# A change to a kernel

A Trainium2 kernel in raw Bass. Each change is traced through the code before it is run; then its result is given, and at the end why.

## The reference

~~~python
import numpy as np
import jax
import jax.numpy as jnp
def _softmax(x, axis=-1):
    return jax.nn.softmax(x, axis=axis)
def _gelu(x):
    return jax.nn.gelu(x, approximate=True)
def _silu(x):
    return jax.nn.silu(x)
def _sigmoid(x):
    return jax.nn.sigmoid(x)
def _layernorm(x, axis=-1, eps=1e-05):
    m = jnp.mean(x, axis=axis, keepdims=True)
    v = jnp.var(x, axis=axis, keepdims=True)
    return (x - m) / jnp.sqrt(v + eps)
def _scatter_add(tgt, idx, src, axis=0):
    return tgt.at[idx].add(src)
def _segment_sum(src, seg, n):
    return jax.ops.segment_sum(src, seg, n)
kernel_name = 'mk_cond_resid_d1_seqx_r8_a8d91d'
def setup_inputs(seed: int=0):
    np.random.seed(seed)
    _w = jnp.asarray
    def _rec_inputs():
        import jax
        import jax.numpy as jnp
        _rk = jax.random.key(seed)
        x = -0.000125 + 0.9999 * jax.random.normal(jax.random.fold_in(_rk, 1), (128, 32, 512), jnp.float32)
        _lenS = 32 - jax.random.randint(jax.random.fold_in(_rk, 7), (128,), 0, max(1, 32 // 4) + 1, jnp.int32)
        _lenS2 = 32 - jax.random.randint(jax.random.fold_in(_rk, 8), (128,), 0, max(1, 32 // 4) + 1, jnp.int32)
        itok_B_3_7 = jax.random.randint(jax.random.fold_in(_rk, 11), (128,), 3, 8, jnp.int32)
        return (x, itok_B_3_7)
    x, itok_B_3_7 = _rec_inputs()
    def _L0_cond_setup():
        import jax, jax.numpy as jnp
        import numpy as np
        MAX_LORAS, OUT, IN = (8, 512, 512)
        B, S = (4, 256)
        key = jax.random.key(seed)
        k1, k2, k3 = jax.random.split(key, 3)
        x = jax.random.normal(k1, (B, S, IN), dtype=jnp.float32)
        weight = jax.random.normal(k2, (MAX_LORAS, OUT, IN), dtype=jnp.float32) * 0.02
        adapter_ids = jax.random.randint(k3, (B,), 0, MAX_LORAS, dtype=jnp.int32)
        return {'x': x, 'weight': weight, 'adapter_ids': adapter_ids}
    _L0_cond_all = _L0_cond_setup()
    _L0_cond_in = {k: v for k, v in _L0_cond_all.items() if k in ('weight',)}
    del _L0_cond_all
    return {'x': x, 'itok_B_3_7': itok_B_3_7, 'L0_cond_weight': _L0_cond_in['weight']}
def reference(x, itok_B_3_7, L0_cond_weight):
    import jax
    import jax.numpy as jnp
    def _L0_cond_ref(x, weight, adapter_ids):
        import jax, jax.numpy as jnp
        import numpy as np
        MAX_LORAS, OUT, IN = (8, 512, 512)
        B, S = (4, 256)
        w = weight[adapter_ids]
        return jnp.einsum('bsi,boi->bso', x, w)
    x = x + _L0_cond_ref(x, L0_cond_weight, itok_B_3_7)
    return x
_drawn_inputs = setup_inputs
def setup_inputs(seed=0):
    import zlib
    import numpy as np
    out = dict(_drawn_inputs(seed))
    spreads = {}
    factors = {}
    for name, (base, spread) in spreads.items():
        noise = np.random.default_rng([zlib.crc32(name.encode()), seed]).standard_normal(out[name].shape)
        drawn = base * np.exp(spread * noise) if base else spread * noise
        out[name] = jnp.asarray(drawn.astype(out[name].dtype))
    for name, factor in factors.items():
        out[name] = (out[name] * factor).astype(out[name].dtype)
    return out
~~~

## The kernel

This version passes the check below. Parts that the changes do not touch are left out, as marked.

~~~python
from contextlib import ExitStack
import numpy as np
import concourse.bass as bass
from concourse import mybir
from concourse.alu_op_type import AluOpType as ALU
# ... lines 6 to 25 stand in the diff
FIRST_KEY = 2048
POOL_TILE = 3
WARM = 2 * P
WARM_UPS = (8, 1, 7, 3, 6)
# ... lines 30 to 36 stand in the diff
def routed_adapter_kernel(nc, x_t, ids, w_t, out):
    f32, f32r, bf16, i32 = (mybir.dt.float32, mybir.dt.float32r, mybir.dt.bfloat16, mybir.dt.int32)
    COPY = mybir.ActivationFunctionType.Copy
    SP_ENGINE, ACT_ENGINE, POOL_ENGINE = mybir.EngineType.SP, mybir.EngineType.Activation, mybir.EngineType.Pool
    out_rows = out.rearrange("b s d -> (b s) d")
    ctx = ExitStack()
    with ctx:
        def sb(name, shape, dt):
            return ctx.enter_context(nc.sbuf_tensor(name, shape, dt))
        def ps(name, shape, dt):
            return ctx.enter_context(nc.psum_tensor(name, shape, dt))
        def sem(name):
            return ctx.enter_context(nc.semaphore(name))
        w_hi = sb("w_hi", [P, ADAPTERS, CHUNKS, D], f32r)
        w_lo = sb("w_lo", [P, ADAPTERS, CHUNKS, D], f32r)
        w_raw = [sb(f"w_raw{n}", [P, CHUNKS, D], f32) for n in range(W_BUFS)]
        x_raw = [sb(f"x_raw{n}", [P, SEQS, CHUNKS, S], f32) for n in range(X_BUFS)]
# ... lines 54 to 66 stand in the diff
        own_weight = sb("own_weight", [P, 2 * ADAPTERS], f32)
        adapter_no = sb("adapter_no", [P, 2 * ADAPTERS], f32)
        ids_row = sb("ids_row", [1, B], i32)
# ... lines 70 to 72 left out
        sum_base = sb("sum_base", [1, 2 * ADAPTERS], bf16)
        least_tiles = sb("least_tiles", [P, ADAPTERS], f32)
        place_no = sb("place_no", [P, SLOTS], f32)
        to_end = sb("to_end", [P, P], bf16)
        row_in_seq = sb("row_in_seq", [P, 1], i32)
        row_base = sb("row_base", [P, 1], f32)
        ids_bf = sb("ids_bf", [1, B], bf16)
# ... lines 80 to 101 stand in the diff
        ids_cast = sem("ids_cast")
        ids_turned = sem("ids_turned")
        constants_ready = sem("constants_ready")
        identity_clean = sem("identity_clean")
        own_ready = sem("own_ready")
        first_found = sem("first_found")
# ... lines 108 to 113 stand in the diff
        rows_ready = sem("rows_ready")
        tables_ready = sem("tables_ready")
        route_step = sem("route_step")
        x_loaded = [sem(f"x_loaded{n}") for n in range(X_BUFS)]
        pool_x_loaded = sem("pool_x_loaded")
        w0_loaded = [sem(f"w0_loaded{c}") for c in range(CHUNKS)]
        w1_loaded = [sem(f"w1_loaded{c}") for c in range(CHUNKS)]
        w_loaded = [sem(f"w_loaded{n}") for n in range(W_BUFS)]
        x0_half_ready = sem("x0_half_ready")
        x_hi_ready = sem("x_hi_ready")
        x_lo_ready = sem("x_lo_ready")
        w0_plus_one = sem("w0_plus_one")
# ... lines 126 to 131 stand in the diff
        tail_stored = sem("tail_stored")
        all_stored = sem("all_stored")
        CONSTANTS = {"from_end": 1, "adapter_no": 2, "own_weight": 4, "earlier": 7, "sum_base": 8, "to_end": 9, "place_no": 10,
                     "least_tiles": 12, "row_in_seq": 13, "identity": 14}
        def load_rank_0(eng, chunks):
            for c in chunks:
                eng.dma_start(w_raw[0][:, c, :], w_t[FIRST_ADAPTER, c, :, 0:D]).then_inc(w0_loaded[c], 16)
# ... lines 139 to 155 left out
        def values_of(engine, table, columns, highest):
            _, values = nc.values_load_multi_w_load_instructions(
                table[0:1, columns], engines=[engine], min_val=0, max_val=highest,
                skip_runtime_bounds_check_because=IN_TABLE)
            return values
# ... lines 161 to 171 stand in the diff
            sp.dma_start(ids_row[:, :], ids.rearrange("(o b) -> o b", o=1)).then_inc(ids_row_loaded, 16)
            load_rank_0(sp, (1, 3))
            def load_tile(t, values):
                n = t % X_BUFS
                if t >= X_BUFS:
                    sp.wait_ge(x_lo_ready, t - X_BUFS + 1)
                for m, b in enumerate(values):
                    load_x(sp, n, m, b)
            def load_pair(t):
                values = values_of(SP_ENGINE, at_of, slice(SEQS * t, SEQS * (t + PAIR)), B)
                for i in range(PAIR):
                    load_tile(t + i, values[SEQS * i:SEQS * i + SEQS])
            sp.wait_ge(first_found, 1)
            first = values_of(SP_ENGINE, first_at, slice(0, FIRST_TILES * SEQS), B)
            load_tile(0, first[0:2])
            load_tile(1, first[SEQS:2 * SEQS])
            sp.wait_ge(seqs_ready, 1)
# ... lines 189 to 213 stand in the diff
            def iota(out_, pattern, base, per_partition):
                nc.gpsimd.iota(out_, pattern, base=base, channel_multiplier=per_partition,
                               allow_small_or_imprecise_dtypes=True).then_inc(constants_ready, 1)
            iota(from_end[:, :], [[-1, B]], B, 0)
            iota(adapter_no[:, :], [[0, 2], [1, ADAPTERS]], 0, 0)
# ... lines 219 to 225 stand in the diff
            nc.gpsimd.memset(sum_base[:, FIRST_ADAPTER:FIRST_ADAPTER + 1], float(FIRST_KEY)).then_inc(constants_ready, 1)
            iota(to_end[:, :], [[0, P]], B, -1)
            iota(place_no[:, :], [[1, SLOTS]], 0, 0)
            nc.gpsimd.memset(least_tiles[:, :], 0.0).then_inc(constants_ready, 1)
            pool.wait_ge(constants_ready, CONSTANTS["least_tiles"] - 1)
            nc.gpsimd.memset(least_tiles[:, FIRST_ADAPTER:FIRST_ADAPTER + 1], float(FIRST_TILES)).then_inc(constants_ready, 1)
            nc.gpsimd.iota(row_in_seq[:, :], [[0, 1]], base=0, channel_multiplier=1).then_inc(constants_ready, 1)
# ... lines 233 to 237 left out
            for c in range(CHUNKS):
                wait_w_loaded(pool, 0, c)
                add_one(nc.gpsimd, 0, slice(c, c + 1)).then_inc(w0_plus_one, 1)
            pool.wait_ge(seqs_ready, 1)
            for m, b in enumerate(values_of(POOL_ENGINE, at_of, slice(POOL_TILE * SEQS, (POOL_TILE + 1) * SEQS), B)):
                load_x(pool, POOL_TILE, m, b, pool_x_loaded)
# ... lines 244 to 249 stand in the diff
                    in_=out_tile[n][:, :], in_offset=None,
                    bounds_check=NO_ROW - 1, oob_is_err=False).then_inc(stored[n], 16)
            for n in range(OUT_BUFS):
                pool.wait_ge(stored[n], 16 * ((TAIL_FROM - 1 - n) // OUT_BUFS + 1))
        @block.scalar
        def _(act):
# ... lines 256 to 272 left out
            def split_x(t):
                if t == POOL_TILE:
                    act.wait_ge(pool_x_loaded, 16 * SEQS)
                else:
                    by_pool = t % X_BUFS == POOL_TILE
                    act.wait_ge(x_loaded[t % X_BUFS], 16 * SEQS * (t // X_BUFS + (not by_pool)))
                if t >= XT_BUFS:
                    act.wait_ge(product_ready, t - XT_BUFS + 1)
                if t == 0:
                    x_hi_part(t, slice(0, CHUNKS // 2)).then_inc(x0_half_ready, 1)
                    x_hi_part(t, slice(CHUNKS // 2, CHUNKS)).then_inc(x_hi_ready, 1)
                else:
                    x_hi_part(t, slice(0, CHUNKS)).then_inc(x_hi_ready, 1)
            def split_weight(j, c):
                if j == 0:
                    act.wait_ge(w0_plus_one, c + 1)
                else:
                    act.wait_ge(w_plus_one, c + 1 if j == 1 else CHUNKS + j - 1)
                nc.scalar.activation(w_hi[:, j, c, :], w_raw[j % W_BUFS][:, c, :], COPY).then_inc(w_hi_ready, 1)
            def copy_out(t):
                n = t % OUT_BUFS
                act.wait_ge(product_ready, t + 1)
# ... lines 295 to 305 stand in the diff
            split_weight(0, 2)
            split_weight(0, 3)
            split_x(1)
            act.wait_ge(ranks_ready, 1)
            second = act.value_load(sorted_key[0:1, 1:2], min_val=0, max_val=MAX_KEY) & (KEY - 1)
            load_rank_1(second, 0)
            split_x(2)
            load_rank_1(second, 1)
# ... lines 314 to 340 stand in the diff
            def link(ins):
# ... lines 342 to 348 stand in the diff
                                           in1=from_end[:, :], op0=ALU.is_equal, op1=ALU.mult).then_inc(route_step, 1)
            nc.vector.tensor_copy(ids_bf[:, :], ids_row[:, :]).then_inc(ids_cast, 1)
            steps[0] += 1
            dve.wait_ge(route_step, steps[0])
            nc.vector.max(first_at[:, :], first_from_end[:, :]).then_inc(first_found, 1)
            dve.wait_ge(constants_ready, CONSTANTS["own_weight"])
            dve.wait_ge(ids_turned, 1)
# ... lines 356 to 382 stand in the diff
            def split_weight(j, c):
                dve.wait_ge(w_hi_ready, j * CHUNKS + c + 1)
                nc.vector.tensor_tensor(w_lo[:, j, c, :], w_raw[j % W_BUFS][:, c, :], w_hi[:, j, c, :].bitcast(f32),
                                        ALU.subtract).then_inc(w_lo_ready, 1)
            def split_x(t):
                dve.wait_ge(x_hi_ready, t + 1)
                nc.vector.tensor_tensor(xt_lo[t % XT_BUFS][:, :, :, :],
                                        x_raw[t % X_BUFS][:, :, :, :].rearrange("p m c r -> p c m r"),
                                        xt_hi[t % XT_BUFS][:, :, :, :].bitcast(f32), ALU.subtract).then_inc(x_lo_ready, 1)
            split_weight(0, 0)
            split_weight(0, 1)
            split_x(0)
            split_weight(0, 2)
            split_weight(0, 3)
# ... lines 397 to 426 stand in the diff
                            wait_w_loaded(dve, j, k)
                            add_one(nc.vector, j, slice(k, k + 1)).then_inc(w_plus_one, 1)
                    elif c == 0:
# ... lines 430 to 445 stand in the diff
            pe.wait_ge(constants_ready, CONSTANTS["to_end"])
            nc.tensor.matmul(sums, ones[0:1, 0:P], sum_base[:, :], start=True, stop=False)
            keep_warm(WARM_UPS[1])
            pe.wait_ge(own_ready, 1)
            nc.tensor.matmul(sums, ones[:, 0:P], own[:, :], start=False, stop=True).then_inc(counts_ready, 1)
# ... lines 451 to 460 stand in the diff
                n, k = t % OUT_BANKS, t % XT_BUFS
                lefts, rights = {"hi": xt_hi, "lo": xt_lo}, {"hi": w_hi, "lo": w_lo}
                def product(left, right, c, start, stop):
                    return nc.tensor.matmul(out_ps[n][:, :], lefts[left][k][:, c, :, :].rearrange("p m r -> p (m r)"),
                                            rights[right][:, bass.ds(rank, 1), c, :].rearrange("p a o -> p (a o)"),
                                            start=start, stop=stop)
                if t == 0:
                    for i, (left, right, c) in enumerate(FIRST_ORDER):
                        if right == "lo":
                            pe.wait_ge(w_lo_ready, c + 1)
                        elif left == "hi":
                            pe.wait_ge(w_hi_ready, c + 1)
                            if c == 0:
                                pe.wait_ge(x0_half_ready, 1)
                            elif c == CHUNKS // 2:
                                pe.wait_ge(x_hi_ready, 1)
                        elif c == 0:
                            pe.wait_ge(x_lo_ready, 1)
                        last = product(left, right, c, i == 0, i == len(FIRST_ORDER) - 1)
                    last.then_inc(product_ready, 1)
# ... lines 481 to 488 stand in the diff
                    product("hi", "hi", c, c == 0, False)
                    product("hi", "lo", c, False, False)
                pe.wait_ge(x_lo_ready, t + 1)
                for c in range(CHUNKS):
                    last = product("lo", "hi", c, False, c == CHUNKS - 1)
# ... lines 494 to 510 stand in the diff
    x = np.asarray(inputs["x"])
    weight = np.asarray(inputs["L0_cond_weight"])
    x_t = np.zeros((B + 1, P, CHUNKS, S), x.dtype)
# ... lines 514 to 524 left out
~~~

## The check

Each version is built for the chip and then run in the instruction-level simulator with its race detector on. The run must end, and the outputs must be finite and agree with the reference within bounds. A version can fail by a data race, a semaphore race, a deadlock, NaN or inf, wrong values, a read of memory that it has not written, or a refusal by the build. The simulator fills memory that was never written with NaN and refuses most reads of bytes that still belong to an earlier tile.

## Change 1, to the kernel above

~~~diff
--- before.py
+++ after.py
@@ -6,20 +6,26 @@
 B, S, D, ADAPTERS = 128, 32, 512, 8
 P = 128
 SEQS = P // S
-MIN_TILES = B // SEQS
+TILES = B // SEQS
 FIRST_TILES = 2
-MAX_TILES = FIRST_TILES + (B + (ADAPTERS - 1) * (SEQS - 1)) // SEQS
-SLOTS = SEQS * MAX_TILES
+LATE_TILE = TILES - ADAPTERS * (SEQS - 1) // SEQS
+PAIR_SEQS = 2
+MAX_PAIRS = 7
+PAIR_BUFS = 2
+PAIRS_AFTER = 29
+SLOTS = B + PAIR_SEQS * MAX_PAIRS
+LATE_SLOT = SEQS * LATE_TILE
+LATE_SLOTS = SLOTS - LATE_SLOT
 CHUNKS = D // P
 W_PITCH = D + 64
 X_BUFS = 10
 XT_BUFS = 4
 W_BUFS = 2
-NEEDED_FROM = (0, 2, 7, 11, 15, 20, 24, 28)
+NEEDED_FROM = (0, 2, 6, 10, 14, 17, 20, 23)
 OUT_BANKS = 4
 OUT_BUFS = 8
 LEAD = XT_BUFS
-TAIL_FROM = 31
+TAIL_FROM = 30
 PAIR = 2
 NEXT_SLOTS = 6 * SEQS
 FIRST_ADAPTER = ADAPTERS - 1
@@ -30,7 +36,11 @@
 FIRST_ORDER = (("hi", "hi", 0), ("hi", "lo", 0), ("hi", "hi", 1), ("hi", "lo", 1), ("hi", "hi", 2), ("lo", "hi", 0),
                ("lo", "hi", 1), ("lo", "hi", 2), ("hi", "lo", 2), ("hi", "hi", 3), ("lo", "hi", 3), ("hi", "lo", 3))
 NO_ROW = B * S
-TAIL_SLOTS = SLOTS - SEQS * TAIL_FROM
+TAIL_SLOT = SEQS * TAIL_FROM
+TAIL_SLOTS = SLOTS - TAIL_SLOT
+TAIL_HALF = (B - TAIL_SLOT) // 2
+BEYOND = 64.0
+LATE_AT = 5
 KEY = ADAPTERS
 MAX_KEY = B * KEY + ADAPTERS - 1 + FIRST_KEY
 IN_TABLE = "the table is written from slots that the program has counted itself, all below this bound"
@@ -54,13 +64,13 @@
         xt_hi = [sb(f"xt_hi{n}", [P, CHUNKS, SEQS, S], f32r) for n in range(XT_BUFS)]
         xt_lo = [sb(f"xt_lo{n}", [P, CHUNKS, SEQS, S], f32r) for n in range(XT_BUFS)]
         out_tile = [sb(f"out_tile{n}", [P, D], f32) for n in range(OUT_BUFS)]
-        row_of = sb("row_of", [P, MAX_TILES], i32)
+        xt_pair = [sb(f"xt_pair{n}", [P, CHUNKS, 2 * PAIR_SEQS, S], f32r) for n in range(PAIR_BUFS)]
+        row_of = sb("row_of", [P, TAIL_FROM], i32)
         at_of = sb("at_of", [1, SLOTS], i32)
         spare = sb("spare", [1, TAIL_SLOTS], f32)
         seq_to = sb("seq_to", [1, TAIL_SLOTS], i32)
-        rank_of_tile = sb("rank_of_tile", [1, MAX_TILES], i32)
-        tile_count = sb("tile_count", [1, 1], i32)
-        tail_count = sb("tail_count", [1, 1], i32)
+        rank_of_tile = sb("rank_of_tile", [1, TILES + MAX_PAIRS], i32)
+        pair_count = sb("pair_count", [1, 1], i32)
         identity = sb("identity", [P, CHUNKS, P], f32)
         earlier = sb("earlier", [P, P], bf16)
         ones = nc.const_aps.tensor(1.0, [P, WARM], bf16)
@@ -80,22 +90,39 @@
         own = sb("own", [P, 2 * ADAPTERS], bf16)
         tiles_i = sb("tiles_i", [P, ADAPTERS], i32)
         sorted_key = sb("sorted_key", [1, ADAPTERS], i32)
-        masked = sb("masked", [P, ADAPTERS], f32)
+        masked = [sb(f"masked{n}", [P, ADAPTERS], f32) for n in range(7)]
+        left_over = sb("left_over", [P, ADAPTERS], f32)
+        is_wide = sb("is_wide", [P, ADAPTERS], f32)
+        is_narrow = sb("is_narrow", [P, ADAPTERS], f32)
         own_key = sb("own_key", [P, 1], f32)
         own_rank = sb("own_rank", [P, 1], f32)
         own_rank_b = sb("own_rank_b", [P, 1], bf16)
         first_tile = sb("first_tile", [P, 1], f32)
         place = sb("place", [P, 1], f32)
+        (own_full, seen, beyond, wide_count, narrow_count, full_count, wide_before, narrow_before, own_wide, wide_end,
+         minus_filled, free_wide, narrow_step, narrow_at, wide_less, late_at, past_full, not_late, late_place, late_slot,
+         pair_base, pairs_narrow) = [
+            sb(name, [P, 1], f32) for name in (
+                "own_full", "seen", "beyond", "wide_count", "narrow_count", "full_count", "wide_before", "narrow_before",
+                "own_wide", "wide_end", "minus_filled", "free_wide", "narrow_step", "narrow_at", "wide_less", "late_at",
+                "past_full", "not_late", "late_place", "late_slot", "pair_base", "pairs_narrow")]
         in_slot = sb("in_slot", [P, SLOTS], bf16)
-        tiles_f = sb("tiles_f", [1, 1], f32)
+        in_late = sb("in_late", [P, LATE_SLOTS], bf16)
         warm = sb("warm", [1, 1], f32)
         out_ps = [ps(f"out_ps{n}", [P, D], f32) for n in range(OUT_BANKS)]
         earlier_ps = ps("earlier_ps", [P, ADAPTERS + 1], f32)
-        slot_ps = ps("slot_ps", [P, SLOTS], f32)
-        rank_ps = ps("rank_ps", [1, MAX_TILES], f32)
-        warm_ps = ps("warm_ps", [P, WARM], f32)
-        count_ps = out_ps[OUT_BANKS - 1]
+        slot_ps = ps("slot_ps", [P, D], f32)
+        count_ps = ps("count_ps", [P, D], f32)
+        warm_ps = ps("warm_ps", [P, D], f32)
+        pair_ps = (warm_ps, count_ps)
+        late_ps = slot_ps[:, D // 2:D // 2 + LATE_SLOTS]
         sums, keys, counts = (count_ps[:, 0:2 * ADAPTERS], count_ps[:, 0:ADAPTERS], count_ps[:, ADAPTERS:2 * ADAPTERS])
+        rank_ps = count_ps[0:1, P:P + LATE_TILE]
+        late_rank_ps = count_ps[0:1, 2 * P:2 * P + LATE_SLOTS]
+        x_pair = [w_raw[0][:, 0, n * PAIR_SEQS * P:(n + 1) * PAIR_SEQS * P].rearrange("p (m c r) -> p m c r", m=PAIR_SEQS, c=CHUNKS)
+                  for n in range(PAIR_BUFS)]
+        pair_rows = PAIR_SEQS * S
+        out_pair = ([w_raw[1][0:pair_rows, c, :] for c in range(CHUNKS)] + [w_raw[0][0:pair_rows, c, :] for c in range(1, CHUNKS)])
         is_own = own[:, ADAPTERS:2 * ADAPTERS]
         ids_ps = earlier_ps[:, ADAPTERS:ADAPTERS + 1]
         ids_row_loaded = sem("ids_row_loaded")
@@ -108,6 +135,8 @@
         earlier_counted = sem("earlier_counted")
         counts_ready = sem("counts_ready")
         ranks_ready = sem("ranks_ready")
+        late_ready = sem("late_ready")
+        late_summed = sem("late_summed")
         slots_ready = sem("slots_ready")
         slots_summed = sem("slots_summed")
         seqs_ready = sem("seqs_ready")
@@ -126,6 +155,12 @@
         w_plus_one = sem("w_plus_one")
         w_hi_ready = sem("w_hi_ready")
         w_lo_ready = sem("w_lo_ready")
+        pair_loaded = [sem(f"pair_loaded{n}") for n in range(PAIR_BUFS)]
+        pair_hi_ready = sem("pair_hi_ready")
+        pair_lo_ready = sem("pair_lo_ready")
+        pair_product_ready = sem("pair_product_ready")
+        pair_half_copied = sem("pair_half_copied")
+        pair_added = sem("pair_added")
         product_ready = sem("product_ready")
         out_copied = sem("out_copied")
         stored = [sem(f"stored{n}") for n in range(OUT_BUFS)]
@@ -161,11 +196,13 @@
         def load_x(eng, n, m, b, loaded=None):
             eng.dma_start(x_raw[n][:, m, :, :], x_t[bass.ds(b, 1), :, :, :].rearrange("b p c r -> (b p) c r")
                           ).then_inc(x_loaded[n] if loaded is None else loaded, 16)
-        def store(eng, n, m, b):
-            eng.dma_start(out[bass.ds(b, 1), :, :].rearrange("b s d -> (b s) d"),
-                          out_tile[n][S * m:S * m + S, :]).then_inc(tail_stored, 16)
-        def conditional(eng, t, tiles):
-            return eng.If(tiles > t)
+        def store(eng, rows, m, b):
+            eng.dma_start(out[bass.ds(b, 1), :, :].rearrange("b s d -> (b s) d"), rows[S * m:S * m + S, :]
+                          ).then_inc(tail_stored, 16)
+        def load_pairs_left(eng):
+            return eng.value_load(pair_count[0:1, 0:1], min_val=0, max_val=MAX_PAIRS)
+        def conditional(eng, u, pairs):
+            return eng.If(pairs > u)
         block = ctx.enter_context(nc.Block())
         @block.sync
         def _(sp):
@@ -189,25 +226,35 @@
             load_tile(2, values_of(SP_ENGINE, at_of, slice(2 * SEQS, 3 * SEQS), B))
             load_pair(4)
             sp.wait_ge(seqs_ready, 2)
-            for t in range(NEXT_SLOTS // SEQS, MIN_TILES, PAIR):
+            for t in range(NEXT_SLOTS // SEQS, LATE_TILE, PAIR):
                 load_pair(t)
             sp.wait_ge(tables_ready, 2)
-            tiles = sp.value_load(tile_count[0:1, 0:1], min_val=MIN_TILES, max_val=MAX_TILES)
-            for t in range(MIN_TILES, MAX_TILES):
-                with conditional(sp, t, tiles):
-                    load_tile(t, values_of(SP_ENGINE, at_of, slice(SEQS * t, SEQS * t + SEQS), B))
-            tail = values_of(SP_ENGINE, seq_to, slice(0, TAIL_SLOTS // 2), B + TAIL_SLOTS - 1)
-            def store_tile(t):
+            for t in range(LATE_TILE, PAIRS_AFTER + 1, PAIR):
+                load_pair(t)
+            pairs = load_pairs_left(sp)
+            def load_narrow(u):
+                k = u % PAIR_BUFS
+                if u >= PAIR_BUFS:
+                    sp.wait_ge(pair_lo_ready, u - PAIR_BUFS + 1)
+                slot = B + PAIR_SEQS * u
+                for m, b in enumerate(values_of(SP_ENGINE, at_of, slice(slot, slot + PAIR_SEQS), B)):
+                    sp.dma_start(x_pair[k][:, m, :, :], x_t[bass.ds(b, 1), :, :, :].rearrange("b p c r -> (b p) c r")
+                                 ).then_inc(pair_loaded[k], 16)
+            sp.wait_ge(w_lo_ready, ADAPTERS * CHUNKS)
+            for u in range(PAIR_BUFS):
+                with conditional(sp, u, pairs):
+                    load_narrow(u)
+            for t in range(PAIRS_AFTER + 1, TILES, PAIR):
+                load_pair(t)
+            for u in range(PAIR_BUFS, MAX_PAIRS):
+                with conditional(sp, u, pairs):
+                    load_narrow(u)
+            tail = values_of(SP_ENGINE, seq_to, slice(0, TAIL_HALF), B + TAIL_SLOTS - 1)
+            for t in range(TAIL_FROM, TILES):
                 sp.wait_ge(out_copied, t + 1)
                 for m in range(2):
-                    store(sp, t % OUT_BUFS, m, tail[2 * (t - TAIL_FROM) + m])
-            for t in range(TAIL_FROM, MIN_TILES):
-                store_tile(t)
-            for t in range(MIN_TILES, MAX_TILES):
-                with conditional(sp, t, tiles):
-                    store_tile(t)
-            tail_tiles = sp.value_load(tail_count[0:1, 0:1], min_val=MIN_TILES - TAIL_FROM, max_val=MAX_TILES - TAIL_FROM)
-            sp.wait_ge(tail_stored, tail_tiles * (16 * SEQS))
+                    store(sp, out_tile[t % OUT_BUFS], m, tail[2 * (t - TAIL_FROM) + m])
+            sp.wait_ge(tail_stored, pairs * (16 * PAIR_SEQS) + 16 * SEQS * (TILES - TAIL_FROM))
             sp.sem_inc(all_stored, 1)
         @block.gpsimd
         def _(pool):
@@ -219,7 +266,7 @@
             nc.gpsimd.memset(own_weight[:, 0:ADAPTERS], float(KEY)).then_inc(constants_ready, 1)
             nc.gpsimd.memset(own_weight[:, ADAPTERS:2 * ADAPTERS], 1.0).then_inc(constants_ready, 1)
             iota(sum_base[:, 0:ADAPTERS], [[1, ADAPTERS]], 0, 0)
-            nc.gpsimd.memset(sum_base[:, ADAPTERS:2 * ADAPTERS], 1.5).then_inc(constants_ready, 1)
+            nc.gpsimd.memset(sum_base[:, ADAPTERS:2 * ADAPTERS], -1.5).then_inc(constants_ready, 1)
             nc.gpsimd.affine_select(out=earlier[:, :], in_=ones[:, 0:P], compare_op=ALU.is_ge, fill=0.0,
                                     base=-1, pattern=[[1, P]], channel_multiplier=-1).then_inc(constants_ready, 1)
             pool.wait_ge(constants_ready, CONSTANTS["earlier"])
@@ -244,6 +291,8 @@
             pool.wait_ge(rows_ready, 1)
             for t in range(TAIL_FROM):
                 n = t % OUT_BUFS
+                if t == LATE_TILE:
+                    pool.wait_ge(rows_ready, 2)
                 pool.wait_ge(out_copied, t + 1)
                 nc.gpsimd.indirect_dma_start(
                     out=out_rows, out_offset=bass.IndirectOffsetOnAxis(ap=row_of[:, t:t + 1], axis=0),
@@ -295,11 +344,22 @@
                 if t >= OUT_BUFS:
                     act.wait_ge(stored[n], 16 * (t // OUT_BUFS))
                 nc.scalar.activation(out_tile[n][:, :], out_ps[t % OUT_BANKS][:, :], COPY).then_inc(out_copied, 1)
-            def copy_out_and_store(t):
-                copy_out(t)
-                act.wait_ge(out_copied, t + 1)
-                for m in range(2):
-                    store(act, t % OUT_BUFS, m + 2, tail[2 * (t - TAIL_FROM) + m])
+            def split_narrow(u):
+                k = u % PAIR_BUFS
+                act.wait_ge(pair_loaded[k], 16 * PAIR_SEQS * (u // PAIR_BUFS + 1))
+                if u >= PAIR_BUFS:
+                    act.wait_ge(pair_product_ready, u - PAIR_BUFS + 1)
+                nc.scalar.activation(xt_pair[k][:, :, 0:PAIR_SEQS, :], x_pair[k].rearrange("p m c r -> p c m r"), COPY
+                                     ).then_inc(pair_hi_ready, 1)
+            def finish_narrow(u):
+                act.wait_ge(pair_product_ready, u + 1)
+                nc.scalar.activation(out_pair[u], pair_ps[u % PAIR_BUFS][pair_rows:2 * pair_rows, :], COPY
+                                     ).then_inc(pair_half_copied, 1)
+                first = 2 * TAIL_HALF + PAIR_SEQS * u
+                ends = values_of(ACT_ENGINE, seq_to, slice(first, first + PAIR_SEQS), B + TAIL_SLOTS - 1)
+                act.wait_ge(pair_added, u + 1)
+                for m, b in enumerate(ends):
+                    store(act, out_pair[u], m, b)
             split_weight(0, 0)
             split_weight(0, 1)
             split_x(0)
@@ -314,27 +374,33 @@
             load_rank_1(second, 2)
             split_x(3)
             load_rank_1(second, 3)
-            for t in range(MIN_TILES - LEAD):
+            for t in range(TILES - LEAD):
                 copy_out(t)
                 split_x(t + LEAD)
+                if t + LEAD == PAIRS_AFTER:
+                    act.wait_ge(tables_ready, 2)
+                    pairs = load_pairs_left(act)
+                    for u in range(PAIR_BUFS):
+                        with conditional(act, u, pairs):
+                            split_narrow(u)
                 for j, c in weight_steps(t):
                     split_weight(j, c)
                 for j in weight_loads(t):
                     load_rank(j)
-            act.wait_ge(tables_ready, 2)
-            tiles = act.value_load(tile_count[0:1, 0:1], min_val=MIN_TILES, max_val=MAX_TILES)
-            tail = values_of(ACT_ENGINE, seq_to, slice(TAIL_SLOTS // 2, TAIL_SLOTS), B + TAIL_SLOTS - 1)
-            for t in range(MIN_TILES - LEAD, MAX_TILES):
-                if t < TAIL_FROM:
-                    copy_out(t)
-                elif t < MIN_TILES:
-                    copy_out_and_store(t)
-                else:
-                    with conditional(act, t, tiles):
-                        copy_out_and_store(t)
-                if t + LEAD < MAX_TILES:
-                    with conditional(act, t + LEAD, tiles):
-                        split_x(t + LEAD)
+            for t in range(TILES - LEAD, TAIL_FROM):
+                copy_out(t)
+            for u in range(MAX_PAIRS):
+                with conditional(act, u, pairs):
+                    finish_narrow(u)
+                if u + PAIR_BUFS < MAX_PAIRS:
+                    with conditional(act, u + PAIR_BUFS, pairs):
+                        split_narrow(u + PAIR_BUFS)
+            tail = values_of(ACT_ENGINE, seq_to, slice(TAIL_HALF, 2 * TAIL_HALF), B + TAIL_SLOTS - 1)
+            for t in range(TAIL_FROM, TILES):
+                copy_out(t)
+                act.wait_ge(out_copied, t + 1)
+                for m in range(2):
+                    store(act, out_tile[t % OUT_BUFS], m + 2, tail[2 * (t - TAIL_FROM) + m])
         @block.vector
         def _(dve):
             steps = [0]
@@ -342,7 +408,7 @@
                 steps[0] += 1
                 ins.then_inc(route_step, 1)
                 dve.wait_ge(route_step, steps[0])
-            first, rest = slice(FIRST_TILES * SEQS, NEXT_SLOTS), slice(NEXT_SLOTS, SLOTS)
+            first, rest = slice(FIRST_TILES * SEQS, NEXT_SLOTS), slice(NEXT_SLOTS, LATE_SLOT)
             dve.wait_ge(constants_ready, CONSTANTS["from_end"])
             dve.wait_ge(ids_row_loaded, 16)
             nc.vector.scalar_tensor_tensor(out=first_from_end[:, :], in0=ids_row[:, :], scalar=float(FIRST_ADAPTER),
@@ -356,27 +422,35 @@
             nc.vector.scalar_tensor_tensor(out=own[:, :], in0=adapter_no[:, :], scalar=ids_ps, in1=own_weight[:, :],
                                            op0=ALU.is_equal, op1=ALU.mult).then_inc(own_ready, 1)
             dve.wait_ge(counts_ready, 1)
-            nc.vector.tensor_tensor_reduce(out=masked[:, :], in0=keys, in1=is_own, scale=1.0,
+            nc.vector.tensor_tensor_reduce(out=masked[0][:, :], in0=keys, in1=is_own, scale=1.0,
                                            scalar=0.0, op0=ALU.mult, op1=ALU.add, accum_out=own_key[:, 0:1]
                                            ).then_inc(route_step, 1)
             dve.wait_ge(constants_ready, CONSTANTS["least_tiles"])
             nc.vector.scalar_tensor_tensor(out=tiles_i[:, :], in0=counts, scalar=1.0 / SEQS, in1=least_tiles[:, :],
                                            op0=ALU.mult, op1=ALU.max).then_inc(route_step, 1)
+            dve.wait_ge(earlier_counted, 1)
+            nc.vector.tensor_tensor_reduce(out=masked[1][:, :], in0=earlier_ps[:, 0:ADAPTERS], in1=is_own,
+                                           scale=1.0 / SEQS, scalar=0.0, op0=ALU.mult, op1=ALU.add,
+                                           accum_out=seen[:, 0:1]).then_inc(route_step, 1)
             steps[0] += 2
             dve.wait_ge(route_step, steps[0])
-            nc.vector.scalar_tensor_tensor(out=masked[:, :], in0=keys, scalar=own_key[:, 0:1], in1=tiles_i[:, :],
+            nc.vector.scalar_tensor_tensor(out=masked[2][:, :], in0=is_own, scalar=1.0, in1=tiles_i[:, :],
+                                           op0=ALU.mult, op1=ALU.mult, accum_out=own_full[:, 0:1]).then_inc(route_step, 1)
+            nc.vector.scalar_tensor_tensor(out=masked[3][:, :], in0=keys, scalar=own_key[:, 0:1], in1=tiles_i[:, :],
                                            op0=ALU.is_gt, op1=ALU.mult, accum_out=first_tile[:, 0:1]
                                            ).then_inc(route_step, 1)
-            steps[0] += 1
+            steps[0] += 2
             dve.wait_ge(route_step, steps[0])
-            dve.wait_ge(earlier_counted, 1)
-            link(nc.vector.tensor_tensor_reduce(out=masked[:, :], in0=earlier_ps[:, 0:ADAPTERS], in1=is_own,
-                                                scale=1.0 / SEQS, scalar=first_tile[:, 0:1], op0=ALU.mult, op1=ALU.add,
-                                                accum_out=place[:, 0:1]))
+            nc.vector.tensor_scalar(beyond[:, :], seen[:, :], own_full[:, 0:1], BEYOND, ALU.is_ge, ALU.mult
+                                    ).then_inc(route_step, 1)
+            steps[0] += 2
+            dve.wait_ge(route_step, steps[0])
+            link(nc.vector.scalar_tensor_tensor(out=place[:, :], in0=seen[:, :], scalar=first_tile[:, 0:1], in1=beyond[:, :],
+                                                op0=ALU.add, op1=ALU.add))
             nc.vector.tensor_scalar(in_slot[:, :], place_no[:, :], 1.0 / SEQS, place[:, 0:1], ALU.mult, ALU.is_equal
                                     ).then_inc(slots_ready, 1)
-            link(nc.vector.tensor_scalar(masked[:, :], keys, own_key[:, 0:1], None, ALU.is_gt))
-            link(nc.vector.tensor_reduce(out=own_rank[:, :], in_=masked[:, :], axis=mybir.AxisListType.X, op=ALU.add))
+            link(nc.vector.tensor_scalar(masked[4][:, :], keys, own_key[:, 0:1], None, ALU.is_gt))
+            link(nc.vector.tensor_reduce(out=own_rank[:, :], in_=masked[4][:, :], axis=mybir.AxisListType.X, op=ALU.add))
             nc.vector.tensor_copy(own_rank_b[:, :], own_rank[:, :]).then_inc(slots_ready, 1)
             dve.wait_ge(slots_summed, 1)
             nc.vector.tensor_copy(at_of[0:1, first], slot_ps[0:1, first]).then_inc(seqs_ready, 1)
@@ -397,30 +471,104 @@
             nc.vector.max(sorted_key[0:1, :], keys[0:1, :]).then_inc(ranks_ready, 1)
             nc.vector.tensor_copy(at_of[0:1, rest], slot_ps[0:1, rest]).then_inc(seqs_ready, 1)
             dve.wait_ge(slots_summed, 2)
-            nc.vector.tensor_copy(rank_of_tile[0:1, :], rank_ps[:, :]).then_inc(tables_ready, 1)
+            nc.vector.tensor_copy(rank_of_tile[0:1, 0:LATE_TILE], rank_ps).then_inc(tables_ready, 1)
             split_x(1)
             link(nc.vector.tensor_scalar(row_in_seq[:, :], row_in_seq[:, :], S - 1, None, ALU.bitwise_and))
             link(nc.vector.tensor_scalar(row_base[:, :], row_in_seq[:, :], float(NO_ROW), None, ALU.add))
-            by_place = slot_ps[:, :].rearrange("p (t m) -> p m t", m=SEQS)
+            by_place = slot_ps[:, 0:LATE_SLOT].rearrange("p (t m) -> p m t", m=SEQS)
             for m in range(SEQS):
                 rows = slice(S * m, S * m + S)
-                last = nc.vector.tensor_scalar(row_of[rows, :], by_place[rows, m, :], -float(S),
+                last = nc.vector.tensor_scalar(row_of[rows, 0:LATE_TILE], by_place[rows, m, :], -float(S),
                                                row_base[rows, 0:1], ALU.mult, ALU.add)
             last.then_inc(rows_ready, 1)
             split_x(2)
-            tail = slice(SLOTS - TAIL_SLOTS, SLOTS)
-            link(nc.vector.scalar_tensor_tensor(out=spare[0:1, :], in0=slot_ps[0:1, tail], scalar=0.0,
+            ones_8 = own_weight[:, ADAPTERS:2 * ADAPTERS]
+            link(nc.vector.scalar_tensor_tensor(out=left_over[:, :], in0=tiles_i[:, :], scalar=-float(SEQS), in1=counts,
+                                                op0=ALU.mult, op1=ALU.add))
+            link(nc.vector.scalar_tensor_tensor(out=is_wide[:, :], in0=left_over[:, :], scalar=SEQS - 1 - 1.5, in1=ones_8,
+                                                op0=ALU.is_equal, op1=ALU.mult, accum_out=wide_count[:, 0:1]))
+            link(nc.vector.scalar_tensor_tensor(out=is_narrow[:, :], in0=left_over[:, :], scalar=-1.0, in1=is_wide[:, :],
+                                                op0=ALU.is_gt, op1=ALU.subtract, accum_out=narrow_count[:, 0:1]))
+            nc.vector.scalar_tensor_tensor(out=masked[0][:, :], in0=tiles_i[:, :], scalar=1.0, in1=ones_8,
+                                           op0=ALU.mult, op1=ALU.mult, accum_out=full_count[:, 0:1]).then_inc(route_step, 1)
+            nc.vector.scalar_tensor_tensor(out=masked[1][:, :], in0=keys, scalar=own_key[:, 0:1], in1=is_wide[:, :],
+                                           op0=ALU.is_gt, op1=ALU.mult, accum_out=wide_before[:, 0:1]).then_inc(route_step, 1)
+            nc.vector.scalar_tensor_tensor(out=masked[2][:, :], in0=keys, scalar=own_key[:, 0:1], in1=is_narrow[:, :],
+                                           op0=ALU.is_gt, op1=ALU.mult, accum_out=narrow_before[:, 0:1]).then_inc(route_step, 1)
+            nc.vector.scalar_tensor_tensor(out=masked[3][:, :], in0=is_own, scalar=1.0, in1=is_wide[:, :],
+                                           op0=ALU.mult, op1=ALU.mult, accum_out=own_wide[:, 0:1]).then_inc(route_step, 1)
+            nc.vector.tensor_tensor(past_full[:, :], seen[:, :], own_full[:, :], ALU.subtract).then_inc(route_step, 1)
+            steps[0] += 5
+            dve.wait_ge(route_step, steps[0])
+            link(nc.vector.tensor_tensor(wide_end[:, :], full_count[:, :], wide_count[:, :], ALU.add))
+            link(nc.vector.tensor_scalar(minus_filled[:, :], wide_end[:, :], float(TILES), -1.0, ALU.min, ALU.mult))
+            link(nc.vector.tensor_scalar(free_wide[:, :], minus_filled[:, :], float(TILES), None, ALU.add))
+            nc.vector.tensor_scalar(narrow_step[:, :], narrow_before[:, :], free_wide[:, 0:1], narrow_before[:, 0:1],
+                                    ALU.min, ALU.add).then_inc(route_step, 1)
+            nc.vector.tensor_scalar(not_late[:, :], past_full[:, :], 0.0, BEYOND, ALU.is_lt, ALU.mult).then_inc(route_step, 1)
+            nc.vector.tensor_scalar(pair_base[:, :], wide_end[:, :], minus_filled[:, 0:1], 2.0, ALU.add, ALU.mult
+                                    ).then_inc(route_step, 1)
+            nc.vector.tensor_scalar(pairs_narrow[:, :], narrow_count[:, :], free_wide[:, 0:1], 0.0, ALU.subtract, ALU.max
+                                    ).then_inc(route_step, 1)
+            steps[0] += 4
+            dve.wait_ge(route_step, steps[0])
+            link(nc.vector.scalar_tensor_tensor(out=narrow_at[:, :], in0=narrow_step[:, :], scalar=0.5, in1=wide_end[:, :],
+                                                op0=ALU.mult, op1=ALU.add))
+            link(nc.vector.scalar_tensor_tensor(out=wide_less[:, :], in0=wide_before[:, :], scalar=full_count[:, 0:1],
+                                                in1=narrow_at[:, :], op0=ALU.add, op1=ALU.subtract))
+            link(nc.vector.scalar_tensor_tensor(out=late_at[:, :], in0=wide_less[:, :], scalar=own_wide[:, 0:1],
+                                                in1=narrow_at[:, :], op0=ALU.mult, op1=ALU.add))
+            link(nc.vector.scalar_tensor_tensor(out=late_place[:, :], in0=past_full[:, :], scalar=late_at[:, 0:1],
+                                                in1=not_late[:, :], op0=ALU.add, op1=ALU.add))
+            link(nc.vector.tensor_scalar(late_slot[:, :], late_place[:, :], float(SEQS), None, ALU.mult))
+            nc.vector.scalar_tensor_tensor(out=in_late[:, :], in0=place_no[:, LATE_SLOT:SLOTS], scalar=late_slot[:, 0:1],
+                                           in1=in_slot[:, LATE_SLOT:SLOTS], op0=ALU.is_equal, op1=ALU.add
+                                           ).then_inc(late_ready, 1)
+            nc.vector.tensor_tensor(pair_count[0:1, :], pair_base[0:1, :], pairs_narrow[0:1, :], ALU.add)
+            split_x(3)
+            split_x(4)
+            dve.wait_ge(late_summed, 2)
+            nc.vector.tensor_copy(at_of[0:1, LATE_SLOT:SLOTS], late_ps[0:1, :])
+            wide_late, tail_late = B - LATE_SLOT, TAIL_SLOT - LATE_SLOT
+            nc.vector.tensor_copy(rank_of_tile[0:1, LATE_TILE:TILES],
+                                  late_rank_ps[:, 0:wide_late].rearrange("o (t m) -> o m t", m=SEQS)[:, 0, :])
+            nc.vector.tensor_copy(rank_of_tile[0:1, TILES:TILES + MAX_PAIRS],
+                                  late_rank_ps[:, wide_late:LATE_SLOTS].rearrange("o (t m) -> o m t", m=PAIR_SEQS)[:, 0, :])
+            by_place = late_ps[:, 0:tail_late].rearrange("p (t m) -> p m t", m=SEQS)
+            for m in range(SEQS):
+                rows = slice(S * m, S * m + S)
+                last = nc.vector.tensor_scalar(row_of[rows, LATE_TILE:TAIL_FROM], by_place[rows, m, :], -float(S),
+                                               row_base[rows, 0:1], ALU.mult, ALU.add)
+            last.then_inc(rows_ready, 1)
+            link(nc.vector.scalar_tensor_tensor(out=spare[0:1, :], in0=late_ps[0:1, tail_late:LATE_SLOTS], scalar=0.0,
                                                 in1=place_no[0:1, 0:TAIL_SLOTS], op0=ALU.is_equal, op1=ALU.mult))
             link(nc.vector.tensor_scalar(spare[0:1, :], spare[0:1, :], float(B), None, ALU.add))
-            by_half = seq_to[0:1, :].rearrange("o (h t m) -> o t h m", h=2, m=SEQS // 2)
-            link(nc.vector.tensor_tensor(by_half, spare[0:1, :].rearrange("o (t h m) -> o t h m", h=2, m=SEQS // 2),
-                                         slot_ps[0:1, tail].rearrange("o (t h m) -> o t h m", h=2, m=SEQS // 2), ALU.subtract))
-            link(nc.vector.tensor_reduce(out=tiles_f[0:1, :], in_=tiles_i[0:1, :], axis=mybir.AxisListType.X, op=ALU.add))
-            link(nc.vector.tensor_scalar(tail_count[0:1, :], tiles_f[0:1, :], -float(TAIL_FROM), None, ALU.add))
-            nc.vector.tensor_copy(tile_count[0:1, :], tiles_f[0:1, :]).then_inc(tables_ready, 1)
-            split_x(3)
-            for t in range(MIN_TILES - LEAD):
-                split_x(t + LEAD)
+            wide_tail = slice(0, 2 * TAIL_HALF)
+            nc.vector.tensor_tensor(seq_to[0:1, wide_tail].rearrange("o (h t m) -> o t h m", h=2, m=SEQS // 2),
+                                    spare[0:1, wide_tail].rearrange("o (t h m) -> o t h m", h=2, m=SEQS // 2),
+                                    late_ps[0:1, tail_late:wide_late].rearrange("o (t h m) -> o t h m", h=2, m=SEQS // 2),
+                                    ALU.subtract)
+            nc.vector.tensor_tensor(seq_to[0:1, 2 * TAIL_HALF:TAIL_SLOTS], spare[0:1, 2 * TAIL_HALF:TAIL_SLOTS],
+                                    late_ps[0:1, wide_late:LATE_SLOTS], ALU.subtract).then_inc(tables_ready, 1)
+            def split_narrow(u):
+                k = u % PAIR_BUFS
+                dve.wait_ge(pair_hi_ready, u + 1)
+                nc.vector.tensor_tensor(xt_pair[k][:, :, PAIR_SEQS:2 * PAIR_SEQS, :], x_pair[k].rearrange("p m c r -> p c m r"),
+                                        xt_pair[k][:, :, 0:PAIR_SEQS, :].bitcast(f32), ALU.subtract
+                                        ).then_inc(pair_lo_ready, 1)
+            def finish_narrow(u):
+                dve.wait_ge(pair_half_copied, u + 1)
+                nc.vector.tensor_tensor(out_pair[u], out_pair[u], pair_ps[u % PAIR_BUFS][0:pair_rows, :], ALU.add
+                                        ).then_inc(pair_added, 1)
+            for t in range(TILES - LEAD):
+                if t + LEAD > LEAD:
+                    split_x(t + LEAD)
+                if t + LEAD == PAIRS_AFTER:
+                    dve.wait_ge(tables_ready, 2)
+                    pairs = load_pairs_left(dve)
+                    for u in range(PAIR_BUFS):
+                        with conditional(dve, u, pairs):
+                            split_narrow(u)
                 for j, c in weight_steps(t):
                     if j == 1 and c == 0:
                         for k in range(CHUNKS):
@@ -430,16 +578,17 @@
                         wait_w_loaded(dve, j, c)
                         add_one(nc.vector, j, slice(0, CHUNKS)).then_inc(w_plus_one, 1)
                     split_weight(j, c)
-            dve.wait_ge(tables_ready, 2)
-            tiles = dve.value_load(tile_count[0:1, 0:1], min_val=MIN_TILES, max_val=MAX_TILES)
-            for t in range(MIN_TILES, MAX_TILES):
-                with conditional(dve, t, tiles):
-                    split_x(t)
+            for u in range(MAX_PAIRS):
+                with conditional(dve, u, pairs):
+                    finish_narrow(u)
+                if u + PAIR_BUFS < MAX_PAIRS:
+                    with conditional(dve, u + PAIR_BUFS, pairs):
+                        split_narrow(u + PAIR_BUFS)
         @block.tensor
         def _(pe):
             def keep_warm(count):
                 for _ in range(count):
-                    nc.tensor.matmul(warm_ps[:, :], ones[:, 0:P], ones[:, :], start=True, stop=True)
+                    nc.tensor.matmul(warm_ps[:, 0:WARM], ones[:, 0:P], ones[:, :], start=True, stop=True)
             keep_warm(WARM_UPS[0])
             pe.wait_ge(ids_cast, 1)
             nc.tensor.matmul(ids_ps, ids_bf[:, :], ones[0:1, 0:1], start=True, stop=True).then_inc(ids_turned, 1)
@@ -451,10 +600,10 @@
             nc.tensor.matmul(earlier_ps[:, 0:ADAPTERS], earlier[:, :], is_own, start=True, stop=True).then_inc(earlier_counted, 1)
             keep_warm(WARM_UPS[2])
             pe.wait_ge(slots_ready, 1)
-            nc.tensor.matmul(slot_ps[:, :], to_end[:, :], in_slot[:, :], start=True, stop=True).then_inc(slots_summed, 1)
+            nc.tensor.matmul(slot_ps[:, 0:SLOTS], to_end[:, :], in_slot[:, :], start=True, stop=True).then_inc(slots_summed, 1)
             keep_warm(WARM_UPS[3])
             pe.wait_ge(slots_ready, 2)
-            nc.tensor.matmul(rank_ps[:, :], own_rank_b[:, :], in_slot[:, :].rearrange("b (t m) -> b m t", m=SEQS)[:, 0, :],
+            nc.tensor.matmul(rank_ps, own_rank_b[:, :], in_slot[:, 0:LATE_SLOT].rearrange("b (t m) -> b m t", m=SEQS)[:, 0, :],
                              start=True, stop=True).then_inc(slots_summed, 1)
             keep_warm(WARM_UPS[4])
             def multiply(t, rank):
@@ -481,8 +630,6 @@
                     return
                 if t >= OUT_BANKS:
                     pe.wait_ge(out_copied, t - OUT_BANKS + 1)
-                elif t == OUT_BANKS - 1:
-                    pe.wait_ge(ranks_ready, 1)
                 pe.wait_ge(w_lo_ready, rank * CHUNKS + CHUNKS)
                 pe.wait_ge(x_hi_ready, t + 1)
                 for c in range(CHUNKS):
@@ -494,17 +641,40 @@
                 last.then_inc(product_ready, 1)
             def rank_of(t):
                 return pe.value_load(rank_of_tile[0:1, t:t + 1], min_val=0, max_val=ADAPTERS - 1)
+            def place_late():
+                pe.wait_ge(late_ready, 1)
+                nc.tensor.matmul(late_ps, to_end[:, :], in_late[:, :], start=True, stop=True).then_inc(late_summed, 1)
+                nc.tensor.matmul(late_rank_ps, own_rank_b[:, :], in_late[:, :], start=True, stop=True).then_inc(late_summed, 1)
+            def multiply_narrow(u):
+                k = u % PAIR_BUFS
+                rank = rank_of(TILES + u)
+                pe.wait_ge(pair_lo_ready, u + 1)
+                if u >= PAIR_BUFS:
+                    pe.wait_ge(pair_added, u - PAIR_BUFS + 1)
+                for c in range(CHUNKS):
+                    for i, right in enumerate((w_hi, w_lo)):
+                        last = nc.tensor.matmul(pair_ps[k][:, :], xt_pair[k][:, c, :, :].rearrange("p m r -> p (m r)"),
+                                                right[:, bass.ds(rank, 1), c, :].rearrange("p a o -> p (a o)"),
+                                                start=c + i == 0, stop=c + i == CHUNKS)
+                last.then_inc(pair_product_ready, 1)
             multiply(0, 0)
             for t in range(1, FIRST_TILES):
                 multiply(t, 0)
             pe.wait_ge(tables_ready, 1)
-            for t in range(FIRST_TILES, MIN_TILES):
+            for t in range(FIRST_TILES, LATE_TILE):
+                if t == LATE_AT:
+                    place_late()
                 multiply(t, rank_of(t))
             pe.wait_ge(tables_ready, 2)
-            tiles = pe.value_load(tile_count[0:1, 0:1], min_val=MIN_TILES, max_val=MAX_TILES)
-            for t in range(MIN_TILES, MAX_TILES):
-                with conditional(pe, t, tiles):
-                    multiply(t, rank_of(t))
+            pairs = load_pairs_left(pe)
+            for t in range(LATE_TILE, PAIRS_AFTER + 1):
+                multiply(t, rank_of(t))
+            pe.wait_ge(w_lo_ready, ADAPTERS * CHUNKS)
+            for u in range(MAX_PAIRS):
+                with conditional(pe, u, pairs):
+                    multiply_narrow(u)
+            for t in range(PAIRS_AFTER + 1, TILES):
+                multiply(t, rank_of(t))
 def kernel(**inputs):
     import concourse.bacc as bacc
     from concourse.bass_utils import run_bass_kernel_spmd
~~~

### Trace

1. The diff, hunk by hunk.
 - Constants: TILES = 32, LATE_TILE = 32 - 24//4 = 26, LATE_SLOT = 104, SLOTS = 142, LATE_SLOTS = 38, TAIL_FROM = 30, TAIL_SLOTS = 22, TAIL_HALF = 4; NEEDED_FROM is shortened.
 - SBUF: `xt_pair` added, `masked` becomes seven tiles, about two dozen scalars added, `in_late` added.
 - PSUM: `slot_ps`, `count_ps`, `warm_ps` are [P, 512]; `rank_ps`, `late_rank_ps` become slices of `count_ps`; `late_ps` is a slice of `slot_ps`; `pair_ps` reuses `warm_ps` and `count_ps`.
 - SBUF aliases: `x_pair` and `out_pair` lie in `w_raw`.
 - Semaphores: late and pair semaphores added.
 - SP: narrow loads, fixed tail stores. Pool: `sum_base` -1.5 and a wait for `rows_ready` 2.
 - ACT: `split_narrow`, `finish_narrow`. DVE: full-tile test, late placement, tables, narrow work.
 - PE: `place_late`, `multiply_narrow`, the `ranks_ready` wait removed.

2. Does the arithmetic of full tiles hold? `counts` is n - 1.5, times 1/4, stored to i32. For n = 3 this is 0.375, giving 0; for n = 4 it is 0.625, giving 1. That is the floor. `left_over` is r - 1.5, so `is_wide` matches r = 3 at 1.5 and `is_narrow` matches r = 1 and 2. With sum r ≤ 24 the full tiles number at least 26, which is LATE_TILE. Closed.

3. Do late places collide? A wide remainder goes to full_count + wide_before. A narrow one goes to wide_end + (min(nb, free) + nb)/2: whole tiles up to 32, then half tiles, which are two slots each. A sequence that is not late gets 64 added, past slot 141/4. `in_late` adds the early `in_slot` columns 104 to 141. The places are disjoint.

4. Do the `route_step` counts match? The first instruction makes 1. `own_key`, `tiles_i`, `seen` make 2, 3, 4, while the wait is 3; the readers there need only `own_key` and `tiles_i`. `own_full` and `first_tile` make 5 and 6, the wait is 5, and `beyond` needs `own_full` and `seen`. `beyond` makes 7 and the wait is 7. The Trainium skill gives the Vector queue as strict FIFO. The later groups add 5 and 4 and count 5 and 4. No mismatch.

5. Banks: four `out_ps`, `earlier_ps`, `slot_ps`, `count_ps`, `warm_ps` make eight, provided a bank goes to each. Eight exist, so space closes.

6. Does `late_ps` in the `slot_ps` bank collide? `place_late` has `pe.wait_ge(late_ready, 1)`, and DVE raises that after its reads of `slot_ps` for `at_of` and `row_of`. DVE then touches only SBUF until `dve.wait_ge(late_summed, 2)`. Ordered both ways.

7. Is `rank_ps`, now `count_ps[0:1, P:P + LATE_TILE]`, ordered against readers of `keys`, which are `count_ps[:, 0:ADAPTERS]`? PE writes it after `pe.wait_ge(slots_ready, 2)`. DVE gives that second increment at the `own_rank_b` copy. DVE then waits `slots_summed` 1, copies `at_of`, runs `split_weight(0, 0)` to `split_weight(0, 3)` and `split_x(0)`, and only then issues `nc.vector.max(sorted_key[0:1, :], keys[0:1, :])`. Its `dve.wait_ge(slots_summed, 2)` comes after this max.

8. Could another wait order that pair? The splits wait on `w_hi_ready` and `x_hi_ready`, raised by ACT after loads and `w0_plus_one`; none of these stems from the rank matmul. PE does not wait `ranks_ready` before it. The old guard `elif t == OUT_BANKS - 1: pe.wait_ge(ranks_ready, 1)` is gone and stood later anyway. In the kernel before the change, `rank_ps` was a tensor of its own. So a TensorE write and a VectorE read of the same bank, both at partition 0, have no order. The Trainium skill's page on PSUM states that such a pair collides even at disjoint columns of one bank and quadrant. By likely timing the matmul runs well before the weights arrive, so the overlap may not occur in time, but nothing enforces it.

9. Is `late_rank_ps` exposed likewise? All `counts` and `keys` reads precede `late_ready`, so no. `pair_ps[1]` is written after PE has `tables_ready` 2, raised after the rank reads. Closed.

10. Can DVE and PE deadlock at `place_late`? PE reaches it at t = 5, after multiplies 2, 3 and 4, which need `x_lo_ready` 5 and `w_lo_ready` of their rank. `split_x(4)` is issued before the `late_summed` wait. Rank 1's low parts are made in the DVE loop after that wait. With at least 20 sequences of adapter 7, tiles 0 to 4 are rank 0 and all is met; with fewer it would hang. The expected count is about 25.6 of 128, so a hang is possible but unlikely, and the draw is not printed.

11. Narrow work. `x_pair` lies in `w_raw[0]` chunk 0, loaded after `sp.wait_ge(w_lo_ready, ADAPTERS * CHUNKS)`, when DVE has finished its last `w_raw` reads and ACT's precede those. ACT and DVE both reach `split_narrow(0)` at t = 25; whether every weight step lies before that depends on `weight_steps`, whose lines are left out. Reuse of a pair bank waits `pair_added` u - 1: u = 2 waits 1. `stop` is true only at c = 3, i = 1. ACT copies partitions 64 to 127, then DVE adds 0 to 63 after `pair_half_copied`, and PE waits for `pair_added`. Ordered.

12. Tail counts: tiles 30 and 31 give 4 stores each, 128 in all; each pair gives 32; SP waits `pairs * 32 + 128`. `seq_to` spans 8 + 14 = 22. Consistent.

13. SBUF: the large tensors make 64 + 64 + 16 + 20 + 8 + 8 + 16 + 2 = 198 KiB, plus 4 KiB for `xt_pair`, which is 202 of about 208. The small tables printed add some 5 KiB; several lines are left out, so the total cannot be formed.

14. Weighing: step 7 is an unordered PE write and DVE read in one PSUM bank on every schedule, if the detector judges by ordering at bank grain; if it judges by bytes or by time, it may stay quiet. Step 10 rests on the data. The forecast is a PSUM bank conflict reported as a data race, with a clean run the main alternative.

Verdict before the run: it fails with a data race (chance of passing: 42 in 100).

### Result

The version failed with a data race.

~~~text
PsumBankConflict: PSUM bank conflict (core 0): DVE READ(count_ps) and the earlier PE WRITE(count_ps) both use PSUM bank 6, partitions 0-31, and nothing orders them: the earlier instruction is PE instruction #25 and engine DVE is only synchronized with PE instructions through #21.
Prior Instruction I-2387 :  PE Matmult wait:S[slots_ready]>=2 out=[dt.float32@count_ps_set+128:[[512, 1], [1, 26]]] in=[dt.bfloat16@in_slot_set:[[142, 128], [4, 26]], dt.bfloat16@own_rank_b_set:[[1, 128], [1, 1]]] start_tensor_calc=True stop_tensor_calc=True tile_size=(128, 32) tile_position=(0, 0)  update:S[slots_summed]++1
Current Instruction I-2064 : DVE Max out=[dt.int32@sorted_key_set:[[8, 1], [1, 8]]] in=[dt.float32@count_ps_set:[[512, 1], [1, 8]]]  update:S[ranks_ready]++1
~~~

## Trying a fix

Step 7 already found this fault: PE instruction #25 is the rank matmul into `count_ps` columns 128 to 153, and the DVE Max over columns 0 to 7 shares bank 6. DVE is synchronized only through #21. A repair can place the existing `slots_summed` 2 wait before that Max.

~~~diff
--- before.py
+++ after.py
@@ -469,7 +469,7 @@
             split_weight(0, 2)
             split_weight(0, 3)
+            dve.wait_ge(slots_summed, 2)
             nc.vector.max(sorted_key[0:1, :], keys[0:1, :]).then_inc(ranks_ready, 1)
             nc.vector.tensor_copy(at_of[0:1, rest], slot_ps[0:1, rest]).then_inc(seqs_ready, 1)
-            dve.wait_ge(slots_summed, 2)
             nc.vector.tensor_copy(rank_of_tile[0:1, 0:LATE_TILE], rank_ps).then_inc(tables_ready, 1)
             split_x(1)
~~~

The moved wait puts the Max behind the rank matmul. It cannot close a cycle: PE needs only `slots_ready` 2 there, which DVE raised before the weight splits, and the warm matmuls wait for nothing. Counts and space stay the same. The later writes to this bank follow `late_ready` and `tables_ready` 2. What remains is a fault in the late or narrow work that the early stop hid, or the hang of step 10, so a pass is more likely than not. Chance of passing: 78 in 100.

The patched version passed the check.

The run confirms that the moved wait removes the conflict and that no later fault shows on these inputs; the patched version was not run on a chip. It cures the fault with a wait that already stood there. It gives up the overlap of the rank matmul with the max and with the copy of `at_of[0:1, rest]`, which reads only `slot_ps`. Step 10's possible hang remains open; a smaller `LATE_AT` is a likely way to mend it, and was not tried.

## Why change 1 failed

The rule, from the check's message and from the Trainium skill's page on PSUM, goes by bank and 32-partition quadrant, not by address. Before the change `rank_ps` was a tensor of its own, and `keys` lay in `out_ps[OUT_BANKS - 1]`, guarded by the removed `pe.wait_ge(ranks_ready, 1)`.

On a chip, the skill page gives PSUM_COLLISION and wrong reads when the two overlap. Here the max follows the weight splits, so overlap is likely rare, yet nothing forbids it (not run).

The trace in hindsight. Steps 7 and 8 decided it and hold. One slip, of no weight: step 1 says `NEEDED_FROM` is shortened, but it keeps eight entries, the last six of them lowered. The result answers step 14's doubt: the checker reports the pair for want of an order in one bank and quadrant, though the columns are disjoint. Step 10's hang stays in the patched version, as its wait at `late_summed` and `LATE_AT` are unchanged; the pass shows only that the drawn ids do not meet it there. Step 11 rested on left-out `weight_steps`, step 13 on a total that cannot be formed, and step 8's timing remark was a guess.

To carry over. When a PSUM tensor of its own becomes a slice of a bank other data already uses, list every access, read or write, to that bank and quadrant, and check that waits, directly or through a chain, order each pair on two different engines, whatever the columns. Here the missing pair was a VectorE read of the old data and the new matmul write.
